# A change to a kernel

A Trainium2 kernel in raw Bass for eight cores. Each change is traced through the code before it is run; then its result is given, and at the end why.

## The inputs

From the reference program:

~~~python
kernel_name = 'mk_early_fusion_d1_tok_img256_r4_07d63d'
~~~

The reference program's inputs, by name, type and shape, before any split over the cores:

~~~text
x: float32 [8, 1, 1024, 64]
txt: float32 [8, 512, 64]
L0_tok_d_gamma_batched: float32 [1024, 1024]
L0_tok_Wq: float32 [64, 64]
L0_tok_bq: float32 [64]
L0_tok_Wk: float32 [64, 64]
L0_tok_bk: float32 [64]
L0_tok_Wv: float32 [64, 64]
L0_tok_bv: float32 [64]
L0_tok_Wo: float32 [64, 64]
L0_tok_bo: float32 [64]
L0_tok_prelu_a: float32 []
L0_attn_fw_norm: float32 [64]
L0_attn_fw_in_proj: float32 [256, 64]
L0_attn_fw_conv_w: float32 [128, 4]
L0_attn_fw_conv_b: float32 [128]
L0_attn_fw_x_proj: float32 [36, 128]
L0_attn_fw_dt_w: float32 [128, 4]
L0_attn_fw_dt_b: float32 [128]
L0_attn_fw_A_log: float32 [128, 16]
L0_attn_fw_D: float32 [128]
L0_attn_fw_out_proj: float32 [64, 128]
L0_attn_bw_norm: float32 [64]
L0_attn_bw_in_proj: float32 [256, 64]
L0_attn_bw_conv_w: float32 [128, 4]
L0_attn_bw_conv_b: float32 [128]
L0_attn_bw_x_proj: float32 [36, 128]
L0_attn_bw_dt_w: float32 [128, 4]
L0_attn_bw_dt_b: float32 [128]
L0_attn_bw_A_log: float32 [128, 16]
L0_attn_bw_D: float32 [128]
L0_attn_bw_out_proj: float32 [64, 128]
L0_ffn_attention_mask: float32 [8, 1, 1, 1024]
L0_ffn_wr: float32 [64, 1]
L0_ffn_br: float32 [1]
L0_ffn_w1: float32 [64, 256]
L0_ffn_b1: float32 [256]
L0_ffn_w2: float32 [256, 64]
L0_ffn_b2: float32 [64]
~~~

## The kernel

This version passes the check below. Parts that the changes do not touch are left out, as marked.

~~~python
from contextlib import ExitStack
import concourse.bass as bass
import concourse.mybir as mybir
from concourse.alu_op_type import AluOpType as ALU
F32 = mybir.dt.float32
BF16 = mybir.dt.bfloat16
ACT = mybir.ActivationFunctionType
AX_X = mybir.AxisListType.X
NCORES = 8
P = 128
DM = 64
TI, TX = 1024, 512
L = TI + TX
NT, NI = L // P, TI // P
DI = 128
NS = 16
RK = 4
CH = 512
NC = L // CH
TC = CH // P
HID = 4 * DM
KK = L // 2 - 1
EPS = 1e-5
TAPS = 4
UNITS = [(1, 2), (0, 0), (0, 1), (1, 1), (0, 2), (1, 0)]
# ... lines 26 to 32 stand in the diff
PACK_MIX = [("w_o2", DM), ("b_o", DM), ("slope", 1), ("ident", P)]
PACK_SSM = [("in_x", 2 * DI), ("conv_w", 2 * 2 * DI), ("norm", 2), ("in_z", 2 * DI), ("bc", 2 * 2 * NS),
            ("out_w", 2 * DM), ("a_log", 2 * TPC), ("conv_b", 2),
# ... lines 36 to 41 left out
def at_least(eng, sem, value):
    if value > 0:
        eng.wait_ge(sem, value)
def build(nc, T, out):
    with ExitStack() as ctx:
        def sb(name, shape, dt=F32):
            return ctx.enter_context(nc.sbuf_tensor(name, shape, dt))
        def sem(name):
            return ctx.enter_context(nc.semaphore(name))
        psum = ctx.enter_context(nc.psum_tensor("psum", [P, 8, 512], F32))
        bank = [psum[:, i, :] for i in range(8)]
        W = {}
# ... lines 54 to 60 left out
        ident = W["ident"]
# ... lines 62 to 64 left out
        a_neg = sb("a_neg", [P, 2 * TPC])
# ... lines 66 to 68 left out
        resid = sb("resid", [P, NT, DM])
# ... lines 70 to 79 left out
        xl_t = front[:, 4 * 2 * CH:4 * 2 * CH + L]
        gamma = sb("gamma", [P, 2, NI, CH])
        y_first = gamma[:, 0, :, :].rearrange("p (s i) t -> p s i t", i=2)
        v_all = sb("v_all", [P, NI, DM])
        r_t = sb("r_t", [P, 2, CH])
# ... lines 85 to 95 stand in the diff
        delta = sb("delta", [P, 2, CH])
        soft = sb("soft", [P, CH])
        u_drive = sb("u_drive", [P, 2, 2, CH])
# ... lines 99 to 111 left out
        hid, y_t = carve(gamma[:, :, :, :].rearrange("p h s t -> p (h s t)"), 2 * L, L // 2)
        w_row = x_pair[:, 0:L]
        hid = hid.rearrange("p (g t) -> p g t", g=2)
        higher = states[:, 0:NT * L // 2].bitcast(BF16).rearrange("p (j t) -> p j t", j=NT)
# ... lines 116 to 123 stand in the diff
        mix_in, ssm_in = sem("mixer_weights_in"), sem("ssm_weights_in")
        dt_in, ffn_in = sem("dt_weights_in"), sem("ffn_weights_in")
        x_in, txt_in = sem("x_in"), sem("text_in")
        gamma_in = [sem(f"gamma_in{i}") for i in range(8)]
        fills = sem("constants_filled")
        pool_fills, zeros_set = sem("pool_constants_filled"), sem("zeros_set")
# ... lines 130 to 136 stand in the diff
        sc_mm, sc_mixed, ret_mm = sem("scores_multiplied"), sem("scores_mixed"), sem("retained_added")
        ret_copied, y_mm = sem("retained_copied"), sem("mixer_out_multiplied")
        halves_done, prelu = sem("prelu_halves_done"), sem("prelu_done")
        s1_done = sem("summed_up")
# ... lines 141 to 147 stand in the diff
        raw_mm, rep_mm = sem("raw_delta_multiplied"), sem("bc_multiplied")
# ... lines 149 to 154 left out
        decay_done, drive_done = sem("decay_done"), sem("drive_done")
        u_in, u_driven = [[sem(f"{n}{i}") for i in range(2)] for n in ("u_spread", "pool_drive_done")]
        scanned, part_done, state_added = sem("scanned"), sem("c_product"), sem("state_added")
        skip_mm, gated, out_mm, added = sem("skip_multiplied"), sem("gated"), sem("out_multiplied"), sem("out_added")
# ... lines 159 to 165 stand in the diff
        hid_mm, hid_done = sem("hidden_multiplied"), sem("hidden_done")
        ffn_mm, y_t_done = sem("ffn_multiplied"), sem("ffn_out_copied")
# ... lines 168 to 171 left out
        def tiles(c):
            return slice(TC * c, TC * (c + 1))
        def cols(c):
            return slice(CH * c, CH * (c + 1))
# ... lines 176 to 178 left out
        def pair(u, j):
            return PAIRS * u + j
# ... lines 181 to 189 left out
        def own(J):
            return sum(not by_pool(k) for k in range(J))
# ... lines 192 to 200 left out
        def last_unit(c):
            return max(k for k in range(NU) if UNITS[k][1] == c)
        def chunk_ready(c):
            return NORM_ORDER.index(c) + 1
# ... lines 205 to 207 left out
        TURN_BANK = {2: 5, 0: 7, 1: 7}
        SCORE_BANK = [0, 2, 2, 4, 4, 4, 4, 4]
        FIRST_MIXED = 3
        MIXING = NI - FIRST_MIXED
# ... lines 212 to 219 stand in the diff
            done = LN_STEPS + IMAGE_LN_STEPS * (n - 1)
            return done + (max(i - 7, 0) if i < LN_STEPS else IMAGE_LN_STEPS)
        def n3_at(m, i):
            own_sums = m == len(FINAL_ORDER) - 1
# ... lines 224 to 230 stand in the diff
            for i in range(8):
# ... lines 232 to 237 left out
            sp.dma_start(packs["ffn"][:, :], T["pack_ffn"]).then_inc(ffn_in, 16)
# ... lines 239 to 250 left out
            for lo, up, ready, value in ((TC, NT, final, 8), (0, TC, out_ready, 1)):
                sp.wait_ge(ready, value)
                sp.dma_start(out[lo * P:up * P, :].rearrange("(t p) d -> p t d", p=P), y_out[:, lo:up, :])\
                    .then_inc(out_stored, 16)
            sp.wait_ge(out_stored, 32)
# ... lines 256 to 261 stand in the diff
            g_.memset(zeros[:, :], 0.0).then_inc(zeros_set, 1)
            def finish_delta(u):
                pool.wait_ge(slog_done, u + 1)
                pool.wait_ge(relu_done, u + 1)
                g_.tensor_tensor(delta[:, u % 2, :], delta[:, u % 2, :], soft[:, :], ALU.add).then_inc(delta_done, 1)
            def delta_x(u):
# ... lines 268 to 270 left out
                at_least(pool, du_mm, 2 * own(pair(u - 1, 0)))
# ... lines 272 to 277 stand in the diff
                pool.wait_ge(c_copied, u + 1)
                if J >= PAIRS:
# ... lines 280 to 285 left out
                    pool.wait_ge(s1_done, 2)
# ... lines 287 to 298 stand in the diff
                                 ALU.mult).then_inc(part_done, 1)
            def half_c_product(u, j):
                J, (d, _) = pair(u, j), UNITS[u]
                pool.wait_ge(scanned, 2 * J + 1)
                pool.wait_ge(state_added, 2 * (J - 3))
                g_.tensor_tensor(y_part(J)[:, 0, :], states_of(d, 2 * j), c_all[:, u % 2, :], ALU.mult).then_inc(part_done, 1)
            def drive_product(u, slot):
                pool.wait_ge(u_in[slot], 32 * (u + 1))
                pool.wait_ge(b_copied, u + 1)
# ... lines 308 to 313 stand in the diff
            for d in (1, 0):
                for k in range(2):
                    o = (2 * d + k) * NS
                    g_.tensor_copy(bc_w[:, d, k, :].rearrange("p (o n) -> p o n", o=8),
                                   W["bc"][:, o:o + NS].rearrange("p (o n) -> p o n", o=1).to_broadcast([P, 8, NS]))\
# ... lines 319 to 324 stand in the diff
                        half_c_product(u, j)
                    if u == 0 and j == 4:
                        g_.memset(xl_t[:, :], 1.0).then_inc(ones_row, 1)
# ... lines 328 to 332 left out
                        drive_product(u, 0)
# ... lines 334 to 339 stand in the diff
            pool.wait_ge(final, 6)
            g_.tensor_tensor(y_out[:, 0:TC, :], y_out[:, 0:TC, :], x_sum[:, 0:TC, :], ALU.add).then_inc(out_ready, 1)
        @block.scalar
        def _(act):
            a = nc.scalar
            act.dma_start(resid[:, NI:NT, :], T["txt"].rearrange("p (t d) -> p t d", d=DM)).then_inc(txt_in, 16)
# ... lines 346 to 352 stand in the diff
            def queries(i):
                act.wait_ge(q_mm, i + 1)
                a.activation(q_ext[:, cols(i)], bank[i][:, :], ACT.Copy).then_inc(q_copied, 1)
            def values():
                act.wait_ge(v_mm, 1)
                a.activation(v_all[:, :, :], bank[4][:, :].rearrange("p (s d) -> p s d", s=NI), ACT.Copy).then_inc(v_copied, 1)
            def retained(hh):
                act.wait_ge(ret_mm, NI * (hh + 1))
                a.activation(r_t[:, hh, :], Y_BANK[:, :], ACT.Copy).then_inc(ret_copied, 1)
            def sum_up(target, x, func, done, **kw):
                for t in range(TC):
                    last = a.activation(target[t], x[t], func, **{k: f[t] if k in ("bias", "accum_out") else f for k, f in kw.items()})
# ... lines 365 to 375 left out
            def mean_and_squares(c):
# ... lines 377 to 380 left out
                sum_up([x_sq[:, c, t, :] for t in range(TC)], tokens_of(resid, c), ACT.Square, var_done,
                       bias=each(stat[:, c, MEAN, :]), accum_out=each(stat[:, c, VAR, :]))
            def variance(c):
                act.wait_ge(var_done, c + 1)
                a.activation(stat[:, c, VE, :], stat[:, c, VAR, :], ACT.Copy, scale=1.0 / DM, bias=EPS)
                a.activation(stat[:, c, VE + 1, :], stat[:, c, VAR, :], ACT.Copy, scale=(1.0 + EPS) / DM, bias=EPS * EPS)\
                    .then_inc(ve_done, 1)
            def middle(c):
                sum_up([x_mid[:, c, t, :] for t in range(TC)], tokens_of(resid, c), ACT.Identity, middle_done,
                       bias=each(stat[:, c, MEAN, :]))
            def new_resid(c):
                n = chunk_ready(c) - 1
                act.wait_ge(ln, ln_at(n, LN_STEPS))
                act.wait_ge(middle_done, c + 1)
                for t in range(TC):
# ... lines 396 to 410 stand in the diff
                a.activation(x_pair[0:DM, 3 + CH * c:3 + CH * (c + 1)], bank[TURN_BANK[c]][0:DM, :], ACT.Copy)
                a.activation(x_pair[DM:P, 2 + CH * c:2 + CH * (c + 1)], bank[TURN_BANK[c]][DM:P, :], ACT.Copy).then_inc(xn_copied, 1)
            def silu_x(u, source):
                d, c = UNITS[u]
                act.wait_ge(conv_mm, u + 1)
                a.activation(xc[:, d, cols(c)], source[:, :], ACT.Silu, bias=W["conv_b"][:, d:d + 1]).then_inc(silu_done, 1)
# ... lines 417 to 447 left out
            def b_copy(u):
# ... lines 449 to 452 left out
                a.activation(b_all[:, u % 2, :], SIDE[:, :], ACT.Copy).then_inc(b_copied, 1)
            def c_copy(u):
                act.wait_ge(c_mm, u + 1)
                at_least(act, part_done, pair(u - 1, 0))
                a.activation(c_all[:, u % 2, :], SIDE[:, :], ACT.Copy).then_inc(c_copied, 1)
            def decays(J):
                u, j = divmod(J, PAIRS)
                d, _ = UNITS[u]
                for i in range(2):
# ... lines 462 to 477 stand in the diff
            nc.scalar.preload_act_table_set("natural_log_exp_and_others")
# ... lines 479 to 492 stand in the diff
                act.wait_ge(out_mm, u + 1)
                if u == NU - 1:
                    act.wait_ge(n3, n3_at(2, 3))
# ... lines 496 to 498 left out
                else:
                    a.activation(resid[:, tiles(c), :], o[:, 0:TC * DM].rearrange("p (t d) -> p t d", t=TC), ACT.Copy)\
                        .then_inc(added, 1)
            def mean_and_squares3(m):
                c = FINAL_ORDER[m]
                act.wait_ge(added, last_unit(c) + 1)
                a.activation(stat3[:, MEAN, tiles(c)], stat3[:, S1, tiles(c)], ACT.Copy, scale=-1.0 / DM).then_inc(mean3_done, 1)
# ... lines 506 to 511 stand in the diff
            def turned(m):
                c = FINAL_ORDER[m]
                act.wait_ge(turned3, m + 1)
                act.wait_ge(ones_row, 1)
                for odd in range(2):
                    a.activation(xl_t[0:DM, cols(c)].rearrange("p (t o q) -> p t o q", o=2, q=P)[:, :, odd, :],
                                 SIDE[DM * odd:DM * (odd + 1), 0:2 * P].rearrange("p (t q) -> p t q", q=P),
                                 ACT.Copy).then_inc(xt_copied, 1)
            def weight_row(m):
                act.wait_ge(row_mm, m + 1)
                a.activation(w_row[:, cols(FINAL_ORDER[m])], bank[ROW_BANK[m]][:, :], ACT.Copy).then_inc(row_copied, 1)
            c_copy(0)
            decays(1)
            retained(0)
# ... lines 526 to 534 stand in the diff
            normed(0)
# ... lines 536 to 544 left out
            mean_and_squares(1)
# ... lines 546 to 552 stand in the diff
            z_copy(1)
            for u in range(1, NU):
# ... lines 555 to 562 stand in the diff
                    if (u, j) == (NU - 2, 6):
# ... lines 564 to 571 stand in the diff
                        z_copy(2)
# ... lines 573 to 590 left out
                    if (u, j) == (NU - 1, 2):
                        mean_and_squares3(1)
# ... lines 593 to 602 stand in the diff
                    a.activation(hid[:, hg, cols(FINAL_ORDER[m])], bank[HID_BANKS[m][hg]][:, :], ACT.Gelu_apprx_tanh,
                                 bias=W["b_1"][:, hg:hg + 1]).then_inc(hid_done, 1)
            def ffn_out(m):
                c = FINAL_ORDER[m]
                act.wait_ge(ffn_mm, m + 1)
                for odd in range(2):
                    rows = slice(DM * odd, DM * (odd + 1))
                    last = a.activation(y_t[rows, c * 256:(c + 1) * 256].rearrange("p (t q) -> p t q", q=P),
# ... lines 611 to 626 stand in the diff
            t_ = nc.tensor
            def mm(o, lhsT, rhs, start=True, stop=True, **kw):
                return t_.matmul(o, lhsT, rhs, start=start, stop=stop, **kw)
# ... lines 630 to 651 left out
            def mixer_out(hh):
# ... lines 653 to 656 left out
                mm(o[:, 0:TC * DM], ident, W["b_o"].rearrange("p (o d) -> p o d", o=1).to_broadcast([P, TC, DM]), stop=False)
                for i in range(TC):
                    last = mm(o[:, i * DM:(i + 1) * DM], r_t[:, hh, i * P:(i + 1) * P], W["w_o2"], start=False, stop=i == TC - 1)
# ... lines 660 to 666 stand in the diff
                    pe.wait_ge(z_copied, 2)
                for q in range(TC):
                    last = t_.transpose(bank[TURN_BANK[c]][:, q * P:(q + 1) * P], x_rms[:, c, q, :, :].rearrange("p a d -> p (a d)"), ident)
                last.then_inc(xn_turned, 1)
            def conv_z(u):
# ... lines 672 to 674 left out
                if u == 0:
# ... lines 676 to 682 stand in the diff
                at_least(pe, added, u - 2)
                mm(SIDE[:, :], gate_w[:, d, :], x_pair[:, at:at + CH]).then_inc(z_mm, 1)
            def conv_x(u, target):
                d, c = UNITS[u]
                o = CH * c + (0 if d == 0 else 3)
                pe.wait_ge(xn_copied, needs(d, c))
# ... lines 689 to 695 stand in the diff
                    pe.wait_ge(z_copied, u + 1)
                mm(target[:, :], tap_w[:, d, 0, :], x_pair[:, o:o + CH], stop=False)
                mm(target[:, :], tap_w[:, d, 1, :], x_pair[:, o + 2:o + 2 + CH], start=False).then_inc(conv_mm, 1)
            def raw_delta(u):
# ... lines 700 to 703 left out
                mm(SIDE[:, :], delta_w[:, d, :], xc[:, d, cols(c)]).then_inc(raw_mm, 1)
            def b_rows(u):
                d, c = UNITS[u]
                pe.wait_ge(relu_done, u + 1)
                mm(SIDE[:, :], bc_w[:, d, 0, :], xc[:, d, cols(c)]).then_inc(rep_mm, 1)
            def c_rows(u):
                d, c = UNITS[u]
                pe.wait_ge(b_copied, u + 1)
                mm(SIDE[:, :], bc_w[:, d, 1, :], xc[:, d, cols(c)]).then_inc(c_mm, 1)
            def stood(u):
                _, c = UNITS[u]
# ... lines 715 to 721 stand in the diff
                    pe.wait_ge(resid_done, c + 1)
                at_least(pe, added, u)
                mm(o[:, 0:TC * DM], ident, resid[:, tiles(c), :], stop=False)
            def project(u):
# ... lines 726 to 738 left out
                for i in range(TC):
                    last = mm(o[:, i * DM:(i + 1) * DM], y_gate[:, i * P:(i + 1) * P], W["out_w"][:, d * DM:(d + 1) * DM],
# ... lines 741 to 768 left out
            def spread_du(J, i):
# ... lines 770 to 780 left out
                spread(bank[DU_BANK + i], J, i, du[:, u % 2, :], turn_of(u)).then_inc(du_mm, 1)
            def skip(u):
                d, c = UNITS[u]
# ... lines 784 to 790 stand in the diff
                kk, s = (2 * j + i) // NSTRIP, strip(J, i)
                pe.wait_ge(part_done, J + 1)
# ... lines 793 to 796 left out
            def prepare_delta():
                pe.wait_ge(dt_in, 16)
                for d in range(2):
                    last = mm(SIDE[:, d * DI:(d + 1) * DI], W["xp_dt"][0:RK, d * DI:(d + 1) * DI],
# ... lines 801 to 810 left out
            for s in range(NI):
                last = mm(bank[4][:, s * DM:(s + 1) * DM], x_t[:, s * P:(s + 1) * P], W["w_v"])
# ... lines 813 to 830 left out
            def turn3(m):
                c = FINAL_ORDER[m]
                pe.wait_ge(n3, n3_at(m, N3_STEPS))
                pe.wait_ge(added, (NU - 2, NU - 1, NU - 1)[m])
                at_least(pe, row_copied, min(m, 1) + (m == 1))
                at_least(pe, xt_copied, 2 * m)
                for q in range(2):
                    t = TC * c + 2 * q
# ... lines 839 to 845 stand in the diff
                    pe.wait_ge(added, NU - 1)
                if m == 2:
                    pe.wait_ge(gated, NU)
                for q in range(TC):
                    t = TC * FINAL_ORDER[m] + q
# ... lines 851 to 856 stand in the diff
                    spread_du(K, i)
# ... lines 858 to 901 left out
            for J in range(PAIRS, END):
# ... lines 903 to 949 left out
                if u == NU - 1:
# ... lines 951 to 954 left out
                    if 2 <= j < 6:
# ... lines 956 to 975 stand in the diff
                for hg in range(2):
                    last = mm(bank[HID_BANKS[m][0]][:, :], W["w_2"][:, hg * P:(hg + 1) * P], hid[:, hg, cols(c)],
                              start=hg == 0, stop=hg == 1)
                last.then_inc(ffn_mm, 1)
            def turn_out(m):
                pe.wait_ge(y_t_done, m + 1)
# ... lines 982 to 988 stand in the diff
                pe.wait_ge(compared, k + 1)
                for t in range(lo, up):
                    last = mm(bank[3][:, t:t + 1], higher[:, j, t * P:(t + 1) * P], ones_b[:, 0:1],
                              start=False, stop=k == len(PIECES) - 1, skip_group_check=True)
# ... lines 993 to 1007 stand in the diff
                ranks(k)
# ... lines 1009 to 1017 left out
        def _(dve):
# ... lines 1019 to 1026 left out
            def mix(p):
# ... lines 1028 to 1032 left out
                v.tensor_tensor(mixed[:, at, :], gamma[:, hh, s:s + 2, :], psum[:, b:b + 2, :], ALU.mult).then_inc(sc_mixed, 1)
            def prelu_and_sum(hh):
                dve.wait_ge(halves_done, hh + 1)
                dve.wait_ge(slope_set, 1)
                v.scalar_tensor_tensor(resid[:, tiles(hh), :], y_under[:, :, :], slope_neg[:, 0:1], y_over[:, :, :], ALU.mult, ALU.add)\
# ... lines 1038 to 1057 stand in the diff
                    lambda: v.tensor_reduce(st(S1), x, AX_X, ALU.add),
                    lambda: v.tensor_scalar(st(MEAN), st(S1), 1.0 / DM, None, ALU.mult),
                    lambda: v.tensor_tensor(xm, x, over(st(MEAN), DM), ALU.subtract),
                    lambda: v.tensor_tensor(xn, xm, xm, ALU.mult),
# ... lines 1062 to 1068 stand in the diff
                ]
                assert len(steps) == LN_STEPS
                for i, step in enumerate(steps):
                    at_least(dve, ln, ln_at(0, i))
# ... lines 1073 to 1100 stand in the diff
                u = J // PAIRS
                dve.wait_ge(b_copied, u + 1)
                dve.wait_ge(du_mm, 2 * own(J) + 2)
                if own_back(J, 3) is not None:
                    dve.wait_ge(scanned, 2 * own_back(J, 3) + 2)
                v.tensor_tensor(drive[:, own(J) % 3, :, :], psum[:, DU_BANK:DU_BANK + 2, :],
                                b_all[:, u % 2, :].rearrange("p (o t) -> p o t", o=1).to_broadcast([P, 2, CH]),
                                ALU.mult).then_inc(drive_done, 1)
# ... lines 1109 to 1152 left out
            def steps_of(norm_steps, n):
                for _ in range(n):
                    next(norm_steps)
            def taps(d):
                v.scalar_tensor_tensor(
# ... lines 1158 to 1160 left out
                    W["conv_w"][:, d * 2 * DI:(d + 1) * 2 * DI].rearrange("p (o c) -> p o c", o=2), ALU.mult, ALU.mult)\
                    .then_inc(prep_v, 1)
# ... lines 1163 to 1176 stand in the diff
                v.tensor_scalar(diag_w[:, d, :], ident, W["skip_d"][:, d:d + 1], None, ALU.mult).then_inc(prep_v, 1)
            steps_of(norm_2, 2)
# ... lines 1179 to 1186 stand in the diff
                own_sums = m == len(FINAL_ORDER) - 1
                def st(k):
                    return stat3[:, k, tiles(c)]
                todo = [
                    lambda: v.tensor_reduce(st(S1), x, AX_X, ALU.add),
                    lambda: v.tensor_scalar(st(MEAN), st(S1), 1.0 / DM, None, ALU.mult),
                    lambda: v.tensor_tensor(y, x, over(st(MEAN), DM), ALU.subtract),
                    lambda: v.tensor_tensor(sq, y, y, ALU.mult),
                    lambda: v.tensor_reduce(st(VAR), sq, AX_X, ALU.add),
# ... lines 1196 to 1225 stand in the diff
                    last = v.scalar_tensor_tensor(hi[:, j * P:(j + 1) * P], w_row[:, j * P:(j + 1) * P], w, W["before"],
                                                  ALU.is_le, ALU.mult, accum_out=row_sum[:, 0, j:j + 1])
                at = slice(max(lo, j + 1) * P, up * P)
                if at.start < at.stop:
                    slot = 1 if up == NT else 2
                    last = v.tensor_scalar(hi[:, at], w_row[:, at], w, 0.0, ALU.is_le, ALU.add,
                                           accum_out=row_sum[:, slot, j:j + 1])
                last.then_inc(compared, 1)
            def last_c_product():
# ... lines 1235 to 1237 left out
                dve.wait_ge(scanned, 2 * J + 2)
# ... lines 1239 to 1245 stand in the diff
                mix(FIRST_MIXED + J)
                if J == 2:
# ... lines 1248 to 1270 left out
            for J in range(PAIRS, END):
# ... lines 1272 to 1276 left out
                    image_norm(1)
# ... lines 1278 to 1296 stand in the diff
                return stat3[:, k, :]
            dve.wait_ge(compared, len(PIECES))
            q = st3(Q)
            v.tensor_tensor(q, row_sum[:, 0, :], W["threshold"], ALU.add).then_inc(final, 1)
            for i in (1, 2):
                dve.wait_ge(final, i)
                v.tensor_tensor(q, q, row_sum[:, i, :], ALU.add).then_inc(final, 1)
            dve.wait_ge(final, 3)
            dve.wait_ge(ranked, len(PIECES))
            v.tensor_tensor(q, bank[3][:, 0:NT], q, ALU.is_lt).then_inc(final, 1)
            dve.wait_ge(final, 4)
            v.tensor_tensor(q, q, st3(WT), ALU.mult).then_inc(final, 1)
# ... lines 1309 to 1315 stand in the diff
            v.tensor_tensor(y_out[:, TC:NT, :], y_out[:, TC:NT, :], x_sum[:, TC:NT, :], ALU.add).then_inc(final, 1)
# ... lines 1317 to 1323 left out
def layouts(I):
# ... lines 1325 to 1329 left out
    def both(n):
        return [np.asarray(I[f"L0_attn_{d}_{n}"]) for d in ("fw", "bw")]
# ... lines 1332 to 1389 left out
~~~

## The check

Each version is built for the chip and then run in the instruction-level simulator with its race detector on. The run must end, and the outputs must be finite and agree with the reference within bounds. A version can fail by a data race, a semaphore race, a deadlock, NaN or inf, wrong values, a read of memory that it has not written, or a refusal by the build. The simulator fills memory that was never written with NaN and refuses most reads of bytes that still belong to an earlier tile.

## Change 1, to the kernel above

~~~diff
--- before.py
+++ after.py
@@ -26,7 +26,7 @@
 NU = len(UNITS)
 NORM_ORDER = [2, 0, 1]
 FINAL_ORDER = [1, 2, 0]
-HID_BANKS = [(0, 1), (2, 4), (0, 1)]
+HID_BANKS = [(4, 5), (0, 1), (4, 2)]
 TPC, NSTRIP, PAIRS = 16, 4, 8
 FIRST_ROWS = 96
 PACK_FIRST = [("x_t", TI), ("w_qq", 2 * DM), ("w_kk", 2 * DM), ("w_v", DM)]
@@ -85,11 +85,12 @@
         y_over = sb("y_over", [P, TC, DM])
         y_under = sb("y_under", [P, TC, DM])
         slope_neg = sb("slope_neg", [P, 1])
+        minus_half = sb("minus_half", [P, 2, TC])
         x_mid = sb("x_mid", [P, NC, TC, DM])
         x_sq = sb("x_sq", [P, NC, TC, DM])
         x_rms = sb("x_rms", [P, NC, TC, 2, DM])
-        stat = sb("stat", [P, NC, 15, TC])
-        S1, MEAN, VAR, VE, LOG, R0, NW, RSTD, SLOPE, MIDDLE = 0, 1, 2, 3, 5, 7, 9, 11, 13, 14
+        stat = sb("stat", [P, NC, 9, TC])
+        S1, MEAN, VAR, VE, RSTD, SLOPE, MIDDLE = 0, 1, 2, 3, 5, 7, 8
         x_pair = sb("x_pair", [P, L + 8])
         xc = sb("xc", [P, 2, L])
         sz = sb("sz", [P, 2, L])
@@ -116,8 +117,8 @@
         xl, sq3 = (b[:, :, :, :].rearrange("p c t d -> p (c t) d") for b in (x_mid, x_sq))
         x_sum, y_out = (b.rearrange("p (t d) -> p t d", t=NT) for b in
                         carve(x_rms[:, :, :, :, :].rearrange("p c t a d -> p (c t a d)"), *[NT * DM] * 2))
-        stat3 = sb("stat3", [P, 12, NT])
-        WT, Q, DOT = 4, 6, 8
+        stat3 = sb("stat3", [P, 8, NT])
+        WT, Q, DOT = 4, 6, 7
         row_sum = sb("row_sum", [P, 3, NT])
         ones_b = sb("ones_b", [P, P], BF16)
         zero_b = sb("zero_b", [P, NT], BF16)
@@ -130,7 +131,7 @@
         prep_v, slope_set = sem("weights_scaled"), sem("slope_negated")
         prep_mm = sem("delta_weights_multiplied")
         prep_a = sem("weights_copied")
-        a_exp = sem("a_exponential")
+        a_exp, a_set = sem("a_exponential"), sem("a_negated")
         pick_done = sem("pick_filled")
         k_mm, k_copied, q_mm, q_copied = sem("k_multiplied"), sem("k_copied"), sem("q_multiplied"), sem("q_copied")
         v_mm, v_copied = sem("v_multiplied"), sem("v_copied")
@@ -141,7 +142,7 @@
         mean_done, var_done, ve_done = sem("mean_done"), sem("squares_summed"), sem("variance_done")
         middle_done, resid_done = sem("middle_subtracted"), sem("resid_done")
         ln = sem("norm_step")
-        ln_log, ln_exp = sem("norm_log"), sem("norm_exp")
+        rooted = sem("norm_roots_done")
         xn_turned, xn_copied = sem("normed_turned"), sem("normed_copied")
         z_mm, z_copied, z_done = sem("gate_multiplied"), sem("gate_copied"), sem("gate_silu_done")
         conv_mm, silu_done = sem("conv_multiplied"), sem("silu_done")
@@ -159,7 +160,7 @@
         ones_row = sem("row_of_ones")
         n3 = sem("norm3_step")
         mean3_done, var3_done, middle3_done = sem("norm3_mean_done"), sem("norm3_squares_summed"), sem("norm3_middle_subtracted")
-        n3_log, n3_exp = sem("norm3_log"), sem("norm3_exp")
+        ve3_done, rooted3 = sem("norm3_variance_done"), sem("norm3_roots_done")
         x_summed = sem("x_summed")
         turned3, xt_copied = sem("turned3"), sem("xl_turned_copied")
         row_mm, row_copied = sem("weight_row_multiplied"), sem("weight_row_copied")
@@ -212,8 +213,8 @@
         PIECES = [*((j, j, NT) for j in (TC, TC + 1)), *((j, TC, NT) for j in range(TC)),
                   *((j, j, NT) for j in range(TC + 2, NT)), *((j, j, TC) for j in range(TC))]
         ROW_BANK = [7, 7, 6]
-        LN_STEPS, N3_STEPS, SUMS = 14, 15, 5
-        IMAGE_LN_STEPS = 6
+        LN_STEPS, N3_STEPS, SUMS = 10, 11, 6
+        IMAGE_LN_STEPS = 2
         def ln_at(n, i):
             if n == 0:
                 return i
@@ -224,7 +225,7 @@
             return (N3_STEPS - SUMS) * m + (i if own_sums else max(i - SUMS, 0))
         NORM_AHEAD = {2: ln_at(1, LN_STEPS), 8: ln_at(2, LN_STEPS)}
         DL_BANK, DU_BANK, Y_BANK, SIDE = 0, 4, bank[6], bank[7]
-        LAST_OUT = bank[5]
+        LAST_OUT, Y_OUT = bank[2], (bank[5], bank[1])
         @block.sync
         def _(sp):
             sp.dma_start(front[0:FIRST_ROWS, 0:first_w], T["first"]).then_inc(x_in, 16)
@@ -256,6 +257,7 @@
         @block.gpsimd
         def _(pool):
             g_ = nc.gpsimd
+            g_.memset(minus_half[:, :, :], -0.5).then_inc(pool_fills, 1)
             g_.memset(x_pair[:, :], 0.0)
             g_.memset(zero_b[:, :], 0.0)
             g_.memset(ones_b[:, :], 1.0).then_inc(pool_fills, 1)
@@ -272,6 +274,20 @@
                 for slot in range(2):
                     at_least(pool, u_in[slot], 32 * (u - 1))
                 g_.tensor_tensor(du[:, u % 2, :], delta[:, u % 2, :], xc[:, d, cols(c)], ALU.mult).then_inc(du_done, 1)
+            def roots(n):
+                c = NORM_ORDER[n]
+                if n == 0:
+                    pool.wait_ge(ln, ln_at(0, 7))
+                else:
+                    pool.wait_ge(ve_done, n)
+                g_.tensor_tensor(stat[:, c, RSTD:RSTD + 2, :], stat[:, c, VE:VE + 2, :], minus_half[:, :, :], ALU.pow).then_inc(rooted, 1)
+            def roots3(m):
+                c = FINAL_ORDER[m]
+                if m < len(FINAL_ORDER) - 1:
+                    pool.wait_ge(ve3_done, m + 1)
+                else:
+                    pool.wait_ge(n3, n3_at(m, 6))
+                g_.tensor_tensor(stat3[:, RSTD, tiles(c)], stat3[:, VE, tiles(c)], minus_half[:, 0, :], ALU.pow).then_inc(rooted3, 1)
             def c_product(u, j):
                 J, (d, _) = pair(u, j), UNITS[u]
                 pool.wait_ge(scanned, 2 * J + 2)
@@ -287,12 +303,8 @@
                 if J in NORM_AHEAD:
                     pool.wait_ge(ln, NORM_AHEAD[J])
                 if u == NU - 2 and j == 7:
-                    pool.wait_ge(n3, n3_at(0, 8))
-                if u == NU - 1 and j == 0:
                     pool.wait_ge(n3, n3_at(0, N3_STEPS))
                 if u == NU - 1 and j == 4:
-                    pool.wait_ge(n3, n3_at(1, 8))
-                if u == NU - 1 and j == 5:
                     pool.wait_ge(n3, n3_at(1, N3_STEPS))
                 g_.tensor_tensor(y_part(J), states_of(d, 2 * j, 2),
                                  c_all[:, u % 2, :].rearrange("p (o t) -> p o t", o=1).to_broadcast([P, 2, CH]),
@@ -308,6 +320,8 @@
                 o = u_drive[:, slot, :, :]
                 g_.tensor_tensor(o, o, b_all[:, u % 2, :].rearrange("p (o t) -> p o t", o=1).to_broadcast([P, 2, CH]),
                                  ALU.mult).then_inc(u_driven[slot], 1)
+            pool.wait_ge(pool_fills, 1)
+            roots(0)
             pool.wait_ge(ssm_in, 16)
             g_.tensor_copy(pick[:, :, :], W["fold"].rearrange("p (m o) -> p m o", o=1).to_broadcast([P, 32, NS]))\
                 .then_inc(pick_done, 1)
@@ -319,6 +333,14 @@
                         .then_inc(pick_done, 1)
             for u in range(NU):
                 for j in range(PAIRS):
+                    if (u, j) == (0, 2):
+                        roots(1)
+                    if (u, j) == (0, 6):
+                        roots(2)
+                    if (u, j) == (NU - 2, 7):
+                        roots3(0)
+                    if (u, j) == (NU - 1, 4):
+                        roots3(1)
                     if pair(u, j) < NU * PAIRS - 1:
                         c_product(u, j)
                     else:
@@ -334,6 +356,8 @@
                     if j == (3 if u == 0 else 4) and len(pool_pairs(u)) > 1:
                         drive_product(u, 1)
             for m, c in enumerate(FINAL_ORDER):
+                if m == len(FINAL_ORDER) - 1:
+                    roots3(m)
                 pool.wait_ge(n3, n3_at(m, N3_STEPS))
                 g_.tensor_tensor(x_sum[:, tiles(c), :], resid[:, tiles(c), :], xl[:, tiles(c), :], ALU.add).then_inc(x_summed, 1)
             pool.wait_ge(x_summed, NC)
@@ -346,7 +370,7 @@
             act.dma_start(packs["mix"][:, :], T["pack_mix"]).then_inc(mix_in, 16)
             act.dma_start(packs["dt"][0:RK, :], T["pack_dt"]).then_inc(dt_in, 16)
             act.dma_start(packs["ssm"][:, :], T["pack_ssm"]).then_inc(ssm_in, 16)
-            nc.scalar.preload_act_table_set("natural_log_exp_and_others")
+            nc.scalar.preload_act_table_set("silu_and_others")
             def keys():
                 act.wait_ge(k_mm, 1)
                 a.activation(k_ext[:, cols(0)], bank[2][:, :], ACT.Copy).then_inc(k_copied, 1)
@@ -396,15 +420,6 @@
                     last = a.activation(resid[:, TC * c + t, :], x_mid[:, c, t, :], ACT.Identity,
                                         scale=stat[:, c, SLOPE, t:t + 1], bias=stat[:, c, MIDDLE, t:t + 1])
                 last.then_inc(resid_done, 1)
-            def root(c):
-                n = chunk_ready(c) - 1
-                if n == 0:
-                    act.wait_ge(ln, ln_at(0, 7))
-                else:
-                    act.wait_ge(ve_done, c + 1)
-                a.activation(stat[:, c, LOG:LOG + 2, :], stat[:, c, VE:VE + 2, :], ACT.Ln).then_inc(ln_log, 1)
-                act.wait_ge(ln_log, n + 1)
-                a.activation(stat[:, c, R0:R0 + 2, :], stat[:, c, LOG:LOG + 2, :], ACT.Exp, scale=-0.5).then_inc(ln_exp, 1)
             def normed(c):
                 n = chunk_ready(c) - 1
                 act.wait_ge(xn_turned, n + 1)
@@ -462,16 +477,13 @@
                     act.wait_ge(dl_mm, 2 * J + i + 1)
                     o, n = bank[DL_BANK + 2 * (J % 2) + i], d * TPC + 2 * j + i
                     a.activation(o[:, :], o[:, :], ACT.Exp, scale=a_neg[:, n:n + 1]).then_inc(decay_done, 1)
-            act.wait_ge(pool_fills, 1)
+            act.wait_ge(pool_fills, 2)
             keys()
-            root(2)
             queries(0)
             queries(1)
+            normed(2)
             act.wait_ge(ssm_in, 16)
-            a.activation(a_neg[:, :], W["a_log"], ACT.Exp).then_inc(a_exp, 1)
-            normed(2)
             values()
-            nc.scalar.preload_act_table_set("silu_and_others")
             act.wait_ge(prep_mm, 1)
             a.activation(delta_w[:, :, :], SIDE[:, 0:2 * DI].rearrange("p (d c) -> p d c", d=2), ACT.Copy).then_inc(prep_a, 1)
             silu_x(0, Y_BANK)
@@ -479,14 +491,11 @@
             raw(0)
             softplus(0)
             b_copy(0)
-            act.wait_ge(prep_v, 3)
+            a.activation(a_neg[:, :], W["a_log"], ACT.Exp).then_inc(a_exp, 1)
+            act.wait_ge(a_exp, 1)
+            a.activation(a_neg[:, :], a_neg[:, :], ACT.Copy, scale=-1.0).then_inc(a_set, 1)
+            act.wait_ge(a_set, 1)
             decays(0)
-            def root3(m):
-                c = FINAL_ORDER[m]
-                act.wait_ge(n3, n3_at(m, 6))
-                a.activation(stat3[:, LOG, tiles(c)], stat3[:, VE, tiles(c)], ACT.Ln).then_inc(n3_log, 1)
-                act.wait_ge(n3_log, m + 1)
-                a.activation(stat3[:, R0, tiles(c)], stat3[:, LOG, tiles(c)], ACT.Exp, scale=-0.5).then_inc(n3_exp, 1)
             def copy_out(u):
                 _, c = UNITS[u]
                 o = SIDE if u < NU - 1 else LAST_OUT
@@ -506,6 +515,8 @@
                 act.wait_ge(mean3_done, m + 1)
                 sum_up(tokens_of(sq3, c), tokens_of(resid, c), ACT.Square, var3_done,
                        bias=each(stat3[:, MEAN, tiles(c)]), accum_out=each(stat3[:, VAR, tiles(c)]))
+                act.wait_ge(var3_done, m + 1)
+                a.activation(stat3[:, VE, tiles(c)], stat3[:, VAR, tiles(c)], ACT.Copy, scale=1.0 / DM, bias=EPS).then_inc(ve3_done, 1)
             def middle3(m):
                 c = FINAL_ORDER[m]
                 sum_up(tokens_of(xl, c), tokens_of(resid, c), ACT.Identity, middle3_done, bias=each(stat3[:, MEAN, tiles(c)]))
@@ -526,9 +537,8 @@
             decays(2)
             relus(0)
             mean_and_squares(0)
+            variance(0)
             decays(3)
-            variance(0)
-            root(0)
             middle(0)
             z_copy(0)
             decays(4)
@@ -546,7 +556,6 @@
             decays(8)
             c_copy(1)
             variance(1)
-            root(1)
             middle(1)
             decays(9)
             new_resid(0)
@@ -555,8 +564,6 @@
                 for j in range(PAIRS):
                     if (u, j) == (1, 1):
                         session(2)
-                    if (u, j) == (NU - 1, 5):
-                        root3(1)
                     if (u, j) == (NU - 2, 5):
                         copy_out(u - 1)
                         mean_and_squares3(0)
@@ -564,8 +571,6 @@
                         middle3(0)
                     if pair(u, j) + 2 < NU * PAIRS:
                         decays(pair(u, j) + 2)
-                    if (u, j) == (NU - 2, 7):
-                        root3(0)
                     if (u, j) == (1, 0):
                         normed(1)
                     if (u, j) == (1, 4):
@@ -593,10 +598,6 @@
                         middle3(1)
                     if u + 2 < NU and j == 6:
                         z_copy(u + 2)
-                    if u == NU - 1 and j == 6:
-                        weight_row(1)
-                    if u == NU - 1 and j == 7:
-                        turned(1)
             def hidden(m):
                 for hg in range(2):
                     act.wait_ge(hid_mm, 2 * m + hg + 1)
@@ -611,16 +612,18 @@
                                         bank[HID_BANKS[m][0]][rows, :].rearrange("p (t o q) -> p t o q", o=2, q=P)[:, :, odd, :],
                                         ACT.Identity, bias=W["b_2"][rows, 0:1])
                 last.then_inc(y_t_done, 1)
+            nc.scalar.preload_act_table_set("gelu_apprx_tanh_and_others")
+            weight_row(1)
+            act.wait_ge(part_done, pair(NU - 2, PAIRS - 1) + 1)
+            hidden(0)
+            turned(1)
+            hidden(1)
             copy_out(NU - 1)
-            root3(2)
-            nc.scalar.preload_act_table_set("gelu_apprx_tanh_and_others")
-            hidden(0)
+            ffn_out(0)
             weight_row(2)
             turned(2)
-            hidden(1)
-            ffn_out(0)
+            ffn_out(1)
             hidden(2)
-            ffn_out(1)
             ffn_out(2)
         @block.tensor
         def _(pe):
@@ -660,7 +663,7 @@
                 last.then_inc(y_mm, 1)
             def turn(c):
                 n = chunk_ready(c) - 1
-                pe.wait_ge(ln, ln_at(n, 12))
+                pe.wait_ge(ln, ln_at(n, 8))
                 if c == 0:
                     pe.wait_ge(z_copied, 1)
                 if c == 1:
@@ -676,7 +679,7 @@
                     pe.wait_ge(prep_v, 2)
                     pe.wait_ge(halves_done, 1)
                 if u == 1:
-                    pe.wait_ge(prep_v, 7)
+                    pe.wait_ge(prep_v, 6)
                     pe.wait_ge(c_copied, 2)
                 if u == 2:
                     pe.wait_ge(c_copied, 3)
@@ -689,7 +692,7 @@
                 if u == 0:
                     pe.wait_ge(prep_v, 1)
                 if u == 1:
-                    pe.wait_ge(prep_v, 7)
+                    pe.wait_ge(prep_v, 6)
                 if u == 2:
                     pe.wait_ge(z_copied, 2)
                 if u > 2:
@@ -715,7 +718,7 @@
                 if u < NU - 1:
                     o = SIDE
                 else:
-                    pe.wait_ge(drive_done, own(NU * PAIRS))
+                    pe.wait_ge(scanned, 2 * NU * PAIRS)
                     o = LAST_OUT
                 pe.wait_ge(ln, ln_at(0, LN_STEPS))
                 if c < TI // CH:
@@ -784,7 +787,7 @@
                 at_least(pe, gated, u)
                 if u == 0:
                     pe.wait_ge(halves_done, 2)
-                pe.wait_ge(prep_v, 7)
+                pe.wait_ge(prep_v, 6)
                 mm(Y_BANK[:, :], diag_w[:, d, :], xc[:, d, cols(c)], skip_group_check=True).then_inc(skip_mm, 1)
             def add_state(J, i):
                 u, j = divmod(J, PAIRS)
@@ -839,7 +842,7 @@
                     last = t_.transpose(SIDE[:, q * P:(q + 1) * P], xl[:, t:t + 2, :].rearrange("p t d -> p (t d)"), ident)
                 last.then_inc(turned3, 1)
             def weight_rows(m):
-                pe.wait_ge(n3, n3_at(m, 14))
+                pe.wait_ge(n3, n3_at(m, 10))
                 if m == 0:
                     pe.wait_ge(xt_copied, 2)
                 if m == 1:
@@ -851,6 +854,20 @@
                     last = mm(bank[ROW_BANK[m]][:, q * P:(q + 1) * P], stat3[:, WT, t:t + 1].to_broadcast([P, P]), ident)
                 last.then_inc(row_mm, 1)
             END = NU * PAIRS
+            def hidden(m):
+                pe.wait_ge(ffn_in, 16)
+                pe.wait_ge(ones_row, 1)
+                pe.wait_ge(xt_copied, 2 * m + 2)
+                if m == 0:
+                    pe.wait_ge(drive_done, own(END))
+                if m == 1:
+                    pe.wait_ge(scanned, 2 * (END - 1))
+                if m == 2:
+                    pe.wait_ge(y_t_done, 1)
+                    pe.wait_ge(added, NU)
+                for hg in range(2):
+                    mm(bank[HID_BANKS[m][hg]][:, :], W["w_1"][:, hg * P:(hg + 1) * P], xl_t[:, cols(FINAL_ORDER[m])])\
+                        .then_inc(hid_mm, 1)
             def spreads(J, K):
                 for i in range(2):
                     spread_delta(J, i)
@@ -956,20 +973,12 @@
                         keep_side()
                     if j == 6:
                         weight_rows(1)
+                        hidden(0)
                     if j == 7:
                         turn3(1)
             for k in (END - 2, END - 1):
                 for i in range(2):
                     add_state(k, i)
-            def hidden(m):
-                pe.wait_ge(ffn_in, 16)
-                pe.wait_ge(ones_row, 1)
-                pe.wait_ge(xt_copied, 2 * m + 2)
-                pe.wait_ge(scanned, 2 * END)
-                at_least(pe, y_t_done, m - 1)
-                for hg in range(2):
-                    mm(bank[HID_BANKS[m][hg]][:, :], W["w_1"][:, hg * P:(hg + 1) * P], xl_t[:, cols(FINAL_ORDER[m])])\
-                        .then_inc(hid_mm, 1)
             def ffn_out(m):
                 c = FINAL_ORDER[m]
                 pe.wait_ge(hid_done, 2 * m + 2)
@@ -982,7 +991,7 @@
                 pe.wait_ge(added, NU)
                 pe.wait_ge(hid_done, 4)
                 for t in range(TC * FINAL_ORDER[m], TC * (FINAL_ORDER[m] + 1), 2):
-                    last = t_.transpose(bank[4 + t // 8][:, t % 8 * DM:(t % 8 + 2) * DM], y_t[:, t * DM:(t + 2) * DM], ident)
+                    last = t_.transpose(Y_OUT[t // 8][:, t % 8 * DM:(t % 8 + 2) * DM], y_t[:, t * DM:(t + 2) * DM], ident)
                 last.then_inc(y_turned, 1)
             def ranks(k):
                 j, lo, up = PIECES[k]
@@ -993,15 +1002,14 @@
                 last.then_inc(ranked, 1)
             stood(NU - 1)
             project(NU - 1)
-            hidden(0)
             hidden(1)
-            pe.wait_ge(pool_fills, 1)
+            ffn_out(0)
+            pe.wait_ge(pool_fills, 2)
             mm(bank[3][:, 0:NT], ones_b[:, :], zero_b[:, :], stop=False, skip_group_check=True)
             ranks(0)
             ranks(1)
             weight_rows(2)
             turn3(2)
-            ffn_out(0)
             ffn_out(1)
             hidden(2)
             for k in range(2, 2 + TC):
@@ -1038,20 +1046,11 @@
                     .then_inc(prelu, 1)
                 dve.wait_ge(prelu, hh + 1)
                 v.tensor_reduce(stat[:, hh, S1, :], resid[:, tiles(hh), :], AX_X, ALU.add).then_inc(s1_done, 1)
-            def newton(st, r, x):
-                return [
-                    lambda: v.tensor_tensor(st(NW), st(R0), st(R0), ALU.mult),
-                    lambda: v.tensor_tensor(st(NW), st(NW), st(x), ALU.mult),
-                    lambda: v.tensor_scalar(st(NW), st(NW), -0.5, 1.5, ALU.mult, ALU.add),
-                    lambda: v.tensor_tensor(st(r), st(NW), st(R0), ALU.mult),
-                ]
             def norm(c):
                 n = chunk_ready(c) - 1
                 x, xm, xn = resid[:, tiles(c), :], x_mid[:, c, :, :], x_sq[:, c, :, :]
                 def st(k):
                     return stat[:, c, k, :]
-                def both(k):
-                    return stat[:, c, k:k + 2, :]
                 twice = xm.rearrange("p t (o d) -> p t o d", o=1).to_broadcast([P, TC, 2, DM])
                 factor = st(RSTD + 1).rearrange("p (t o q) -> p t o q", o=1, q=1).to_broadcast([P, TC, 2, DM])
                 steps = [
@@ -1062,7 +1061,6 @@
                     lambda: v.tensor_reduce(st(VAR), xn, AX_X, ALU.add),
                     lambda: v.tensor_scalar(st(VE), st(VAR), 1.0 / DM, EPS, ALU.mult, ALU.add),
                     lambda: v.tensor_scalar(st(VE + 1), st(VAR), (1.0 + EPS) / DM, EPS * EPS, ALU.mult, ALU.add),
-                    *newton(both, RSTD, VE),
                     lambda: v.tensor_tensor(x_rms[:, c, :, :, :], twice, factor, ALU.mult),
                     lambda: v.tensor_tensor(xn, xm, over(st(RSTD), DM), ALU.mult),
                     lambda: v.scalar_tensor_tensor(x, xn, 2.0, x, ALU.mult, ALU.add),
@@ -1073,28 +1071,23 @@
                     if i == 0:
                         dve.wait_ge(txt_in, 16)
                     if i == 7:
-                        dve.wait_ge(ln_exp, n + 1)
+                        dve.wait_ge(rooted, n + 1)
                     step().then_inc(ln, 1)
                     yield i
             def image_norm(c):
                 n = chunk_ready(c) - 1
                 def st(k):
                     return stat[:, c, k, :]
-                def both(k):
-                    return stat[:, c, k:k + 2, :]
                 twice = x_mid[:, c, :, :].rearrange("p t (o d) -> p t o d", o=1).to_broadcast([P, TC, 2, DM])
                 factor = st(RSTD + 1).rearrange("p (t o q) -> p t o q", o=1, q=1).to_broadcast([P, TC, 2, DM])
                 steps = [
-                    *newton(both, RSTD, VE),
                     lambda: v.tensor_tensor(x_rms[:, c, :, :, :], twice, factor, ALU.mult),
                     lambda: v.tensor_scalar(st(SLOPE), st(RSTD), 2.0, 1.0, ALU.mult, ALU.add),
                 ]
                 assert len(steps) == IMAGE_LN_STEPS
                 for i, step in enumerate(steps):
-                    at_least(dve, ln, ln_at(n, 7 + i) if i < IMAGE_LN_STEPS - 1 else ln_at(n, 12))
                     if i == 0:
-                        dve.wait_ge(ln_exp, n + 1)
-                    if i == 4:
+                        dve.wait_ge(rooted, n + 1)
                         dve.wait_ge(middle_done, c + 1)
                     step().then_inc(ln, 1)
             def products(J):
@@ -1163,14 +1156,12 @@
                 v.tensor_scalar(gate_w[:, d, :], W["in_z"][:, d * DI:(d + 1) * DI], W["norm"][:, d:d + 1], None,
                                 ALU.mult).then_inc(prep_v, 1)
             norm_2 = norm(2)
-            steps_of(norm_2, 12)
+            steps_of(norm_2, 8)
             keys()
             dve.wait_ge(ssm_in, 16)
             taps(1)
             mix(0)
             v.tensor_scalar(slope_neg[:, :], W["slope"], -1.0, None, ALU.mult).then_inc(slope_set, 1)
-            dve.wait_ge(a_exp, 1)
-            v.tensor_scalar(a_neg[:, :], a_neg[:, :], -1.0, None, ALU.mult).then_inc(prep_v, 1)
             mix(1)
             taps(0)
             for d in range(2):
@@ -1179,8 +1170,8 @@
             finish_delta(0)
             delta_x(0)
             mix(2)
-            dve.wait_ge(pool_fills, 1)
-            def norm3(m, steps):
+            dve.wait_ge(pool_fills, 2)
+            def norm3(m):
                 c = FINAL_ORDER[m]
                 y, sq = xl[:, tiles(c), :], sq3[:, tiles(c), :]
                 x = LAST_OUT[:, 0:TC * DM].rearrange("p (t d) -> p t d", t=TC)
@@ -1196,30 +1187,27 @@
                     lambda: v.tensor_scalar(st(VE), st(VAR), 1.0 / DM, EPS, ALU.mult, ALU.add),
                     lambda: v.tensor_tensor(sq, y, W["w_r"].rearrange("p (o d) -> p o d", o=1).to_broadcast([P, TC, DM]), ALU.mult),
                     lambda: v.tensor_reduce(st(DOT), sq, AX_X, ALU.add),
-                    *newton(st, RSTD, VE),
                     lambda: v.tensor_tensor(st(WT), st(DOT), st(RSTD), ALU.mult),
                     lambda: v.tensor_scalar(st(WT), st(WT), W["b_r"][:, 0:1], None, ALU.add),
                     lambda: v.tensor_tensor(y, y, over(st(RSTD), DM), ALU.mult),
                 ]
                 assert len(todo) == N3_STEPS
-                for i in steps:
+                for i in range(N3_STEPS):
                     if i < SUMS and not own_sums:
                         continue
                     at_least(dve, n3, n3_at(m, i))
                     if i == 0:
                         dve.wait_ge(out_mm, last_unit(c) + 1)
-                    if i == SUMS and not own_sums:
-                        dve.wait_ge(var3_done, m + 1)
                     if i == 6:
                         dve.wait_ge(ffn_in, 16)
                     if i == 6 and not own_sums:
                         dve.wait_ge(middle3_done, m + 1)
                     if i == 8:
-                        dve.wait_ge(n3_exp, m + 1)
+                        dve.wait_ge(rooted3, m + 1)
                     todo[i]().then_inc(n3, 1)
             def compare(k):
                 j, lo, up = PIECES[k]
-                dve.wait_ge(n3, n3_at(FINAL_ORDER.index(j // TC), 14))
+                dve.wait_ge(n3, n3_at(FINAL_ORDER.index(j // TC), 10))
                 dve.wait_ge(row_copied, 2 if up == NT else 3)
                 w, hi = stat3[:, WT, j:j + 1], higher[:, j, :]
                 if lo == j:
@@ -1239,7 +1227,6 @@
                 dve.wait_ge(c_copied, u + 1)
                 dve.wait_ge(state_added, 2 * (J - 3))
                 v.tensor_tensor(y_part(J)[:, 1, :], states_of(d, 2 * j + 1), c_all[:, u % 2, :], ALU.mult).then_inc(last_part, 1)
-            BEFORE_ROOT, AFTER_ROOT = range(8), range(8, N3_STEPS)
             END = NU * PAIRS
             def scans_and_mix(J):
                 scans(J, (0,))
@@ -1278,19 +1265,14 @@
                 if j == 1:
                     gate(u - 1)
                 if u == NU - 2 and j == 7:
-                    norm3(0, BEFORE_ROOT)
-                if u == NU - 1 and j == 0:
-                    norm3(0, AFTER_ROOT)
+                    norm3(0)
                 if u == NU - 1 and j == 4:
-                    norm3(1, BEFORE_ROOT)
-                if u == NU - 1 and j == 5:
-                    norm3(1, AFTER_ROOT)
+                    norm3(1)
             last_c_product()
             compare(0)
             gate(NU - 1)
             compare(1)
-            norm3(2, BEFORE_ROOT)
-            norm3(2, AFTER_ROOT)
+            norm3(2)
             for k in range(2, len(PIECES)):
                 compare(k)
             def st3(k):
@@ -1309,7 +1291,7 @@
             dve.wait_ge(final, 5)
             dve.wait_ge(y_turned, NC)
             for k, (lo, up) in enumerate(((0, 8), (8, NT))):
-                v.tensor_tensor(y_out[:, lo:up, :], bank[4 + k][:, 0:(up - lo) * DM].rearrange("p (t d) -> p t d", d=DM),
+                v.tensor_tensor(y_out[:, lo:up, :], Y_OUT[k][:, 0:(up - lo) * DM].rearrange("p (t d) -> p t d", d=DM),
                                 over(q[:, lo:up], DM), ALU.mult).then_inc(final, 1)
             dve.wait_ge(final, 7)
             dve.wait_ge(x_summed, NC)
~~~

### Trace

1. Hunks in order.
 - `HID_BANKS` becomes (4,5),(0,1),(4,2).
 - `minus_half` is new; `stat` shrinks 15→9 rows and `stat3` 12→8, with new row indices.
 - `a_set`, `rooted`, `ve3_done`, `rooted3` replace the log/exp semaphores.
 - `LN_STEPS` is 10, `N3_STEPS` 11, `SUMS` 6, `IMAGE_LN_STEPS` 2.
 - `LAST_OUT` moves from bank 5 to 2; `Y_OUT` is banks 5 and 1.
 - GpSimd gains the `minus_half` fill, `roots` and `roots3`; two `n3` waits in `c_product` go.
 - ScalarE loses `root` and `root3`, negates `a_neg` itself, and gets a new tail order.
 - TensorE: `turn`, `prep_v`, `stood`, `weight_rows`, `hidden`, `turn_out` and the tail order change.
 - VectorE: `newton` goes, `norm`, `image_norm` and `norm3` shorten, and the final product reads `Y_OUT`.

2. Row indices. `stat`: VE 3–4, RSTD 5–6, SLOPE 7, MIDDLE 8, so 9 rows fit. `stat3`: S1 0, MEAN 1, VAR 2, VE 3, WT 4, RSTD 5, Q 6, DOT 7, so 8 rows fit and none overlap.

3. Norm counts. Chunk 2 has steps 0–9. `roots(0)` waits `ln_at(0, 7)` = 7, which is the increment of the VE+1 step, index 6. Step 7 waits `rooted` 1. `turn` waits `ln_at(0, 8)` = 8, the x_rms step. For n = 1, `ln_at(1, 8)` = 10 + 0 + 1 = 11, again x_rms, and the last step gives 12, which `NORM_AHEAD[2]` expects. For n = 2 the end is 14. These agree.

4. `minus_half` before its use: its memset increments `pool_fills` to 1, and `pool.wait_ge(pool_fills, 1)` stands before `roots(0)`. The printed users of the older fills now wait for 2. Closed. Whether `ALU.pow` is accepted on GpSimd, the Trainium skill does not say.

5. Can `roots(2)` at (0, 6) hang? It needs `ve_done` 2 from `variance(1)`, which ScalarE issues after `decays(8)` and `c_copy(1)`. Those need unit 1's delta and `c_rows(1)`. Where unit 1's delta is finished, and where TensorE places `c_rows(1)`, are in left-out lines. No cycle is shown by the printed lines, so this stays a risk only.

6. `norm3` counts. For m = 0 and 1 only steps 6–10 run, five each. m = 2 runs all eleven, starting at `n3` = 10. `roots3(2)` waits `n3_at(2, 6)` = 16, the VE step. Step 8 waits `rooted3` 3. The end is 21. The dropped `var3_done` wait on VectorE is covered: ScalarE waits `var3_done` before writing VE, and only afterwards issues `middle3`, whose semaphore VectorE awaits at step 6. Counts close.

7. Banks 4 and 5 for `hidden(0)`: the wait `drive_done` `own(END)` means that every VectorE product has read them. Where the last `spread_du` is issued relative to j = 6 lies in left-out lines. Banks 0 and 1 for `hidden(1)`: pair 46 uses `DL_BANK + 0` and `+ 1`, and `scanned` 94 covers it. Bank 2 for `LAST_OUT`: pair 47 uses banks 2 and 3, and `stood` waits `scanned` 96. Closed.

8. Banks at the end. `ffn_out(0)` writes bank 4 after `hid_done` 2. `hidden(2)` writes banks 4 and 2 after `y_t_done` 1 and `added` 6, and `copy_out(5)` itself waits `n3_at(2, 3)` = 13, past VectorE's reads of `LAST_OUT`. `Y_OUT` banks 5 and 1 were read by `hid_done` 4, which `turn_out` awaits. All ordered.

9. `hid` overlays gamma columns 0–3071, which `y_first` covers too. ScalarE waits `part_done` 40 and `hid_mm`; TensorE issues `hidden(0)` in the last unit's j = 6. Which buffer `y_part` uses in the last unit is left out; nothing printed contradicts the wait.

10. Removed block: `root3(2)`. ScalarE's old tail was `copy_out(NU - 1)`, then `root3(2)`, whose Exp raised `n3_exp` to 3. VectorE's step 8 waited on that. So `n3` reaching its end for m = 2 implied that ScalarE had passed `copy_out(5)`; the Trainium skill states that ScalarE's queue is strict FIFO. Now step 8 waits `rooted3`, raised by GpSimd. Does anything else carry that order?

11. The reader is in GpSimd's closing loop, printed in full by the hunk, at m = 2, c = 0: `roots3(m)`, `pool.wait_ge(n3, n3_at(m, N3_STEPS))` = 21, then `g_.tensor_tensor(x_sum[:, tiles(c), :], resid[:, tiles(c), :], xl[:, tiles(c), :], ALU.add)`. There is no wait on `added`.

12. The writer is `copy_out(5)`, with `UNITS[5]` = (1, 0), so c = 0. Three lines of `copy_out` are left out, but the `else` branch writes `resid[:, tiles(c), :]` from `o`. `x_sum` takes its residual from `resid`, and no printed line stores the last unit's `LAST_OUT` there otherwise. `copy_out(5)` is thus the store of chunk 0's final residual.

13. Walk `n3` from 13 to 21: VAR and VE, the `ffn_in` wait, the products with `w_r`, `rooted3`, WT, and y times RSTD. None awaits ScalarE's `added`. VectorE's earlier waits, `row_copied` 2 in `compare(0)` and `compare(1)`, come from `weight_row(1)`, ahead of `copy_out` in the ScalarE queue. `project`'s `out_mm` precedes both sides. `roots3(2)` waits only for `n3` 16. The sole link runs the wrong way: `copy_out(5)` waits for `n3` 13, after which both engines go on unordered.

14. ScalarE may also come late: `copy_out(5)` now follows `hidden(0)`, `turned(1)` and `hidden(1)`, and `hidden(1)` depends on TensorE matmuls issued after `project(5)`. GpSimd could read the older residual for tiles 0–3. TensorE's `added` waits do not guard this GpSimd read.

15. Forecast, by order: the unordered write by `copy_out(5)` against GpSimd's `x_sum` read of `resid[:, 0:4, :]` is present on every schedule and should be reported by the race detector. Stale values would be its consequence. The possible hang at `roots(2)` and the `pow` operand rest on unseen matters and rank lower. A data race is expected.

Verdict before the run: it fails with a data race (chance of passing: 10 in 100).

### Result

The version failed with a data race.

~~~text
RaceCondition: Single-core race (core 0)
READ(resid) without proper synchronization with prior op WRITE(resid) which is Activation instruction #247, but this READ is only synchronized with Activation instructions through #240.
Prior Instruction I-890 : ACT Activation wait:S[norm3_step]>=13 out=[dt.float32@resid_set:[[768, 128], [1, 256]]] in=[dt.float32@psum_set+1024:[[4096, 128], [1, 256]], 0, 1, 0] func=ActivationFunctionType.Copy  update:S[out_added]++1
Current Instruction I-401 :  PL TensorTensor wait:S[norm3_step]>=21 out=[dt.float32@x_rms_set:[[1536, 128], [1, 256]]] in=[dt.float32@resid_set:[[768, 128], [1, 256]], dt.float32@x_mid_set:[[768, 128], [1, 256]]] op=AluOpType.add  update:S[x_summed]++1
~~~

## Trying a fix

Steps 10 to 13 found it: instruction I-401 is GpSimd's `x_sum` read after `n3` 21, and I-890 is `copy_out(5)` after `n3` 13. Nothing carries `added` to GpSimd. For `m` 0 and 1, `middle3_done` still does, so only the last turn needs a wait.

~~~diff
--- before.py
+++ after.py
@@ -359,4 +359,5 @@
                 if m == len(FINAL_ORDER) - 1:
                     roots3(m)
+                    pool.wait_ge(added, NU)
                 pool.wait_ge(n3, n3_at(m, N3_STEPS))
                 g_.tensor_tensor(x_sum[:, tiles(c), :], resid[:, tiles(c), :], xl[:, tiles(c), :], ALU.add).then_inc(x_summed, 1)
~~~

`added` reaches 6 only when `copy_out(5)` has written `resid`, so the read follows the write. The wait stands after `roots3(2)`, and `copy_out(5)` needs only `out_mm` 6, `n3` 13 and the ScalarE work ahead of it, none of which needs this late GpSimd step, so no cycle forms. The remaining risk is a second race in the reordered tail, such as a bank or the `hid` overlay, which the first report hid. Chance of passing: 84 in 100.

The patched version passed the check.

The run confirms that the added wait closes the reported pair and that no later fault stood behind it in the simulator; the patched version was not run on a chip. The patch cures the fault: the read now follows the write. It gives up only the overlap of GpSimd's last `x_sum` addition with `copy_out(5)`, an overlap that was the race, and keeps the whole change.

## Why change 1 failed

The rule that decides the case is the one the Trainium skill's overview page states: engines run independently and synchronize only through semaphores. Before the change, `root3(2)` stood behind `copy_out(NU - 1)` on ScalarE, so its `n3_exp` increment vouched for the copy too, and the end of `n3` carried that to GpSimd. A chip could therefore read the old residual for tiles 0 to 3 (not run).

The trace in hindsight. The forecast was right, by the true cause. Step 10 decided it, finding the order lost with `root3(2)`; steps 11 to 13 followed it to the pair that the message names. Step 1's list slips: `a_set` replaces no log/exp semaphore but is added beside `a_exp`, which stays. Step 12 inferred the write from the printed branch because the branch condition is left out; the message settles it. Steps 5, 7 and 9 left doubts on left-out lines, and step 4 left `ALU.pow` open. The patched version keeps those lines and passes, so the check settles the hang, the banks, the overlay and the build for itself.

To carry over. When a step of a chain moves to another engine, list what the old engine's completion also vouched for, here an earlier copy on its queue, and check that every reader of that data is still ordered after it, by a wait of its own or through a chain of other waits.
